# A change to a kernel

A Trainium2 kernel in raw Bass. Each change is traced through the code before it is run; then its result is given, and at the end why.

## The inputs

From the reference program:

~~~python
kernel_name = 'mk_early_fusion_d2_tok_img768_r4_841083'
~~~

The reference program's inputs, by name, type and shape:

~~~text
x: float32 [64, 3, 64, 64]
txt: float32 [64, 32, 192]
L0_tok_conv_w: float32 [192, 3, 16, 16]
L0_tok_conv_b: float32 [192]
L0_tok_pos_table: float32 [1024, 192]
L0_attn_ln1_w: float32 [192]
L0_attn_ln1_b: float32 [192]
L0_attn_ln2_w: float32 [192]
L0_attn_ln2_b: float32 [192]
L0_attn_decay: float32 [192]
L0_attn_first: float32 [192]
L0_attn_Wk_a: float32 [192, 192]
L0_attn_Wv_a: float32 [192, 192]
L0_attn_Wr_a: float32 [192, 192]
L0_attn_Wo_a: float32 [192, 192]
L0_attn_Wk_f: float32 [768, 192]
L0_attn_Wv_f: float32 [192, 768]
L0_attn_Wr_f: float32 [192, 192]
L0_ffn_w_fc: float32 [768, 192]
L0_ffn_b_fc: float32 [768]
L0_ffn_w_proj: float32 [192, 768]
L0_ffn_b_proj: float32 [192]
L0_ffn_alpha_e: float32 [3]
L0_ffn_alpha_r: float32 [3]
L1_attn_w_in: float32 [576, 192]
L1_attn_w_out: float32 [192, 192]
L1_ffn_router_w: float32 [8, 192]
L1_ffn_w1: float32 [8, 512, 192]
L1_ffn_w2: float32 [8, 192, 512]
~~~

## The kernel

This version passes the check below. Parts that the changes do not touch are left out, as marked.

~~~python
from contextlib import ExitStack
import numpy as np
import concourse.bass as bass
from concourse import mybir
# ... lines 5 to 10 stand in the diff
RMAX = bass.bass_isa.ReduceOp.max
RADD = bass.bass_isa.ReduceOp.add
P = 128
B, T, C = 64, 48, 192
TP, TX = 16, 32
HC = C // 2
NG, GB = 8, 8
GT = GB * T
NT = 3 * NG
KC = 768 // P
HID = 768
HCH = HID // P
ROWS = GB + GB // 2
TS = T + 1
EPS = 1e-5
NEG = -1e38
NH, DH = 12, 16
# ... lines 28 to 33 stand in the diff
NS = NP // 2
SETW = 2 * NH * T
BIAS_NAMES = ("conv_b",)
class Straight:
    def __init__(self, sem):
        self.sem, self.n = sem, 0
    def on(self, eng):
        self.eng = eng
        return self
    def did(self, ins):
        self.n += 1
        ins.then_inc(self.sem, 1)
    def settle(self):
        self.eng.wait_ge(self.sem, self.n)
class Steps:
    def __init__(self, eng, sem, per=0):
        self.eng, self.sem, self.per, self.base, self.n = eng, sem, per, 0, 0
    def turn(self, i):
        assert self.n in (0, self.per)
        self.base, self.n = i * self.per, 0
    def did(self, ins):
        self.n += 1
        ins.then_inc(self.sem, 1)
    def settle(self):
        self.eng.wait_ge(self.sem, self.base + self.n)
    def end(self):
        assert self.n == self.per, (self.n, self.per)
def bcast(ap, n, at):
    v = ap.unsqueeze(at)
# ... lines 63 to 75 stand in the diff
        H = sb("H", [P, NT, C])
        ident = sb("ident", [P, P])
        identb = sb("identb", [P, P], BF16)
        neghalf = sb("neghalf", [P, 16])
        stat = sb("stat", [P, 3, 6])
# ... lines 81 to 83 left out
        def norm(v, steps, src, dst, var_ready, rstd_ready, count, ready=None):
# ... lines 85 to 93 left out
            for j in range(3):
                ins = v.tensor_scalar(dst[:, j, :], src[:, j, :], mv[:, j, 0:1], rstd[:, j:j + 1],
                                      ALU.subtract, ALU.mult)
                if ready is None:
                    steps.did(ins)
                else:
                    ins.then_inc(ready, 1)
        def rsqrt(g, var_ready, rstd_ready, count):
# ... lines 102 to 108 stand in the diff
            MX = sb("MX", [P, 16], F32, att)
            wout = sb("wout", [HC, 2, C], BF16, att)
            Vi = sb("Vi", [P, NP, C], BF16, att)
            stage = ExitStack()
            with stage:
# ... lines 114 to 116 left out
                with real:
# ... lines 118 to 120 left out
                    ffn_and_project(nc, straight, passed, a, sem, sb, PS, H, ident, norm, rsqrt, Q, K, V, MX, SC, Qp, Kp)
                    quantise_qkv(nc, straight, passed, a, sem, sb, PS, SC, Q, K, V, Qp, Kp, Vi, wout, MX)
# ... lines 123 to 126 left out
                score_maximum(nc, straight, passed, sem, sb, PS, SC, Qp, Kp, Qs, Ks)
                softmax_rows(nc, straight, passed, sem, sb, PS, SC, Qp, Kp, Qs, Ks, E, RS)
                CTX = sb("CTX", [P, NP, C], F32, stage)
                context(nc, straight, passed, sem, sb, PS, SC, identb, E, RS, Vi, CTX)
                Y = E[:, 0:4, :].rearrange("p a n -> p (a n)").rearrange("p (j c) -> p j c", c=C)
                R = E[:, 4:8, :].rearrange("p a n -> p (a n)").rearrange("p (j c) -> p j c", c=C)
                project_out(nc, straight, passed, sem, sb, PS, SC, H, identb, norm, rsqrt, CTX, wout, Y, R)
# ... lines 134 to 144 stand in the diff
        def sb(name, shape, dt=F32):
            return sb_(name, shape, dt, scope)
        s = {n: sem("p2_" + n) for n in (
            "weights", "set_ready", "var", "rstd", "norm", "turned_f", "turned_g", "xf", "xg", "up", "gelu",
            "down", "h3", "qk", "qk_in", "v", "v_in", "f_dve", "g_dve", "m_dve", "wmaxes", "wmax_all",
            "zeros")}
        w0 = sb("w0", [HC, 2, HID])
        w1 = sb("w1", [P, HCH, C])
# ... lines 153 to 177 left out
        with nc.Block() as block:
            @block.sync
            def _(sp):
                def load(dst, src):
                    sp.dma_start(dst, src).then_inc(s["weights"], 16)
# ... lines 183 to 193 left out
            def _(gp):
                for x in (Qp, Kp):
                    gp.memset(x[:, :, :].rearrange("p c n -> p (c n)").bitcast(F32), 0.0).then_inc(s["zeros"], 1)
                gp.wait_ge(s["wmaxes"], 1)
                gp.partition_all_reduce(wmax[:, 1:2], wmax[:, 0:1], P, RMAX).then_inc(s["wmax_all"], 1)
                with gp.Fori(0, 2 * NG) as n:
                    rsqrt(gp, s["var"], s["rstd"], n + 1)
            @block.vector
            def _(v):
# ... lines 203 to 206 left out
                v.wait_ge(s["weights"], 16 * NW)
# ... lines 208 to 257 left out
                v.tensor_scalar(win[:, :, :], win[:, :, :], -MAGIC, None, ALU.add).then_inc(s["set_ready"], 1)
# ... lines 259 to 272 left out
                def norm_project(g, first=False):
                    proj.turn(g)
                    v.wait_ge(s["down"], g + 1)
# ... lines 276 to 285 left out
                def largest(g, behind):
                    maxima.turn(g)
                    v.wait_ge(s["norm"], (g + behind) * 6 + 6)
# ... lines 289 to 316 left out
            def _(pe):
                pe.wait_ge(s["set_ready"], 1)
                def turn(src, dst, turned):
                    for c in range(2):
                        for j in range(3):
                            mm = pe.transpose(dst[0:HC, c, j * P:(j + 1) * P], src[:, j, c * HC:(c + 1) * HC],
                                              ident[:, :])
                    mm.then_inc(turned, 1)
# ... lines 325 to 399 left out
def seen(eng, held):
    eng.sem_inc(held, 1)
(S_WIN, S_WOUT, S_Q, S_K, S_V, S_X, S_SCORE, S_ATT, S_CTX, S_Y, S_RN) = range(11)
class Scales:
    def __init__(self, v, steps, table):
        self.v, self.st, self.t = v, steps, table
    def col(self, k):
        return self.t[:, k:k + 1]
    def op(self, dst, src, s1, s2, op0, op1=None):
        if op1 is None:
            ins = self.v.tensor_scalar(self.col(dst), self.col(src), s1, None, op0)
        else:
            ins = self.v.tensor_scalar(self.col(dst), self.col(src), s1, s2, op0, op1)
# ... lines 413 to 417 left out
def quantise_qkv(nc, straight, passed, a, sem, sb_, PS, SC, Q, K, V, Qp, Kp, Vi, wout, MX):
    scope = ExitStack()
    with scope:
        def sb(name, shape, dt=F32):
            return sb_(name, shape, dt, scope)
# ... lines 423 to 442 left out
            def _(gp):
                gp.wait_ge(s["maxes"], 1)
                gp.partition_all_reduce(MX[:, 8:13], MX[:, 0:5], P, RMAX).then_inc(s["all"], 1)
# ... lines 446 to 490 left out
def score_maximum(nc, straight, passed, sem, sb_, PS, SC, Qp, Kp, Qs, Ks):
    scope = ExitStack()
# ... lines 493 to 498 left out
            def _(sp):
                for buf in range(2):
                    stage_qk(sp, Qp, Kp, Qs, Ks, buf, buf, s)
                with sp.Fori(1, NG // 2) as i:
                    for buf in range(2):
                        sp.wait_ge(s["used"], i * 2 + buf - 1)
                        stage_qk(sp, Qp, Kp, Qs, Ks, i * 2 + buf, buf, s)
# ... lines 506 to 520 left out
            def _(gp):
                gp.wait_ge(s["maxes"], 1)
                gp.partition_all_reduce(m[:, 3:4], m[:, 0:1], P, RMAX).then_inc(s["all"], 1)
# ... lines 524 to 528 left out
                loop = Steps(v, s["loop_dve"], 4)
# ... lines 530 to 552 left out
def softmax_rows(nc, straight, passed, sem, sb_, PS, SC, Qp, Kp, Qs, Ks, E, RS):
    scope = ExitStack()
    with scope:
        def sb(name, shape, dt=F32):
            return sb_(name, shape, dt, scope)
# ... lines 558 to 564 left out
            def _(sp):
                for buf in range(2):
                    stage_qk(sp, Qp, Kp, Qs, Ks, buf, buf, s)
                with sp.Fori(1, NG // 2) as i:
                    for buf in range(2):
                        sp.wait_ge(s["used"], i * 2 + buf - 1)
                        stage_qk(sp, Qp, Kp, Qs, Ks, i * 2 + buf, buf, s)
            @block.tensor
            def _(pe):
                with pe.Fori(0, NG // 2) as i:
                    for buf in range(2):
                        pe.wait_ge(s["staged%d" % buf], i * 32 + 32)
                        for half in range(2):
                            score_matmuls(pe, PS, Qs, Ks, buf, half).then_inc(s["scores"], 1)
                        pe.wait_ge(s["scores"], i * 4 + buf * 2 + 2)
                        pe.sem_inc(s["used"], 1)
                        pe.wait_ge(s["free"], i * 4 + buf * 2 + 2)
# ... lines 582 to 631 left out
def context(nc, straight, passed, sem, sb_, PS, SC, identb, E, RS, Vi, CTX):
    scope = ExitStack()
    with scope:
        def sb(name, shape, dt=F32):
            return sb_(name, shape, dt, scope)
# ... lines 637 to 643 left out
        with nc.Block() as block:
            @block.sync
            def _(sp):
                def stage(g):
                    for r0, r1, q0, w in ((0, PP, 0, 0), (0, T, 64, 1), (64, PP, 0, 1)):
                        sp.dma_start(Vs[r0:r1, w, :, :], Vi[q0:q0 + r1 - r0, bass.ds(g * 4, 4), :]
                                     ).then_inc(s["staged"], 16)
                stage(0)
                with sp.Fori(1, NG) as g:
                    sp.wait_ge(s["ctx"], g * 1)
                    stage(g)
# ... lines 655 to 665 left out
            def _(pe):
                with pe.Fori(0, NG) as g:
# ... lines 668 to 680 left out
                    for q in range(4):
                        pe.wait_ge(s["at"], g * 4 + q + 1)
                        seen(pe, passed)
                        for j in range(4):
                            for c in range(3):
                                for e in range(2):
                                    o, k, par = 64 * (j % 2), (j // 2) * 3 + c, j % 2
# ... lines 688 to 697 left out
            def _(act):
                with act.Fori(0, NG) as g:
                    for q in range(4):
                        act.wait_ge(s["turned"], g * 4 + q + 1)
# ... lines 702 to 704 left out
                    for par in range(2):
                        act.activation(CTX[0:PP, bass.ds(g * 4, 4), par * HC:(par + 1) * HC],
                                       PS[0:PP, 4 + par, 0:4 * HC].rearrange("p (q n) -> p q n", q=4),
                                       ACT.Identity).then_inc(s["ctx_in" if par else "free"], 1)
            @block.vector
            def _(v):
# ... lines 711 to 713 left out
                loop = Steps(v, s["loop_dve"], 1)
# ... lines 715 to 732 left out
                v.wait_ge(s["all"], 1)
# ... lines 734 to 740 left out
def project_out(nc, straight, passed, sem, sb_, PS, SC, H, identb, norm, rsqrt, CTX, wout, Y, R):
    scope = ExitStack()
    with scope:
        def sb(name, shape, dt=F32):
            return sb_(name, shape, dt, scope)
        s = {n: sem("p7_" + n) for n in ("loop_dve", "cf", "ci", "turned", "cT", "y", "y_in", "max", "var",
# ... lines 747 to 751 left out
        hn = sb("hn7", [P, 3, C])
        m = sb("m7", [P, 4])
        LOOP = 10
        with nc.Block() as block:
            @block.gpsimd
            def _(gp):
                with gp.Fori(0, NG) as g:
                    rsqrt(gp, s["var"], s["rstd"], g + 1)
                gp.wait_ge(s["maxes"], 1)
                gp.partition_all_reduce(m[:, 2:3], m[:, 0:1], P, RMAX).then_inc(s["all"], 1)
            @block.scalar
            def _(act):
                with act.Fori(0, NG) as g:
                    act.activation(cf[0:PP, :, :], CTX[0:PP, bass.ds(g * 4, 4), :], ACT.Identity,
                                   scale=SC[0:PP, 16:17], bias=SC[0:PP, 17:18]).then_inc(s["cf"], 1)
                    act.wait_ge(s["turned"], g + 1)
# ... lines 768 to 780 left out
            def _(pe):
                with pe.Fori(0, NG) as g:
# ... lines 783 to 789 left out
                    mm.then_inc(s["turned"], 1)
# ... lines 791 to 798 left out
            def _(v):
# ... lines 800 to 804 left out
                loop = Steps(v, s["loop_dve"], LOOP)
                with v.Fori(0, NG) as g:
                    loop.turn(g)
                    v.wait_ge(s["cf"], g + 1)
                    v.tensor_scalar(Ci[0:PP, :, :], cf[0:PP, :, :], -MAGIC, None, ALU.add).then_inc(s["ci"], 1)
# ... lines 810 to 812 left out
                    v.wait_ge(s["norm"], g * 3 + 3)
# ... lines 814 to 818 left out
                    v.tensor_reduce(m[:, 1:2],
                                    PS[:, 2:4, :].rearrange("p k (j c) -> p (k j) c", c=256)[:, 0:3, 0:C],
                                    AX.XY, ALU.max, apply_absolute_value=True).then_inc(s["max"], 1)
# ... lines 822 to 827 left out
                v.wait_ge(s["all"], 1)
# ... lines 829 to 834 left out
def batch_norm(nc, straight, passed, sem, sb_, PS, SC, H, Y, R):
    scope = ExitStack()
    with scope:
        def sb(name, shape, dt=F32):
            return sb_(name, shape, dt, scope)
        s = {n: sem("p8_" + n) for n in ("ones", "r", "mean", "centred", "square", "var", "vard", "pow",
                                         "maxes", "all", "pool")}
        ones = sb("ones8", [P, P])
        SQ = sb("SQ", [P, NT, C])
# ... lines 844 to 851 stand in the diff
                gp.memset(ones[:, :], 1.0 / (B * T)).then_inc(s["ones"], 1)
                gp.memset(nhalf[:, :], -0.5).then_inc(s["pool"], 1)
                gp.wait_ge(s["pool"], 1)
                gp.wait_ge(s["vard"], 1)
                gp.tensor_tensor(out=vr[:, :], in0=vr[:, :], in1=nhalf[:, :], op=ALU.pow).then_inc(s["pow"], 1)
                gp.wait_ge(s["maxes"], 1)
                gp.partition_all_reduce(m[:, 1:2], m[:, 0:1], P, RMAX).then_inc(s["all"], 1)
            @block.scalar
            def _(act):
                for k in range(NQ):
                    act.wait_ge(s["centred"], k + 1)
                    act.activation(SQ[:, k * QT:(k + 1) * QT, :], R[:, k * QT:(k + 1) * QT, :], ACT.Square
                                   ).then_inc(s["square"], 1)
            @block.tensor
            def _(pe):
                pe.wait_ge(s["ones"], 1)
                for n, (src, ready, done) in enumerate(((R, "r", "mean"), (SQ, "square", "var"))):
                    for k in range(NT):
                        if k % QT == 0:
                            pe.wait_ge(s[ready], k // QT + 1)
                        mm = pe.matmul(PS[:, n, 0:C], ones[:, :], src[:, k, :], start=k == 0, stop=k == NT - 1)
                    mm.then_inc(s[done], 1)
            @block.vector
            def _(v):
# ... lines 876 to 885 left out
                v.wait_ge(s["r"], NQ)
# ... lines 887 to 892 left out
                v.wait_ge(s["centred"], NQ)
# ... lines 894 to 898 left out
                v.wait_ge(s["all"], 1)
                st.did(v.tensor_scalar(SC[:, S_RN:S_RN + 1], m[:, 1:2], 1e-8, 1.0 / QMAX, ALU.max, ALU.mult))
                st.settle()
                sc.inverse(16, S_RN)
                st.did(v.tensor_scalar(R[:, :, :], R[:, :, :], SC[:, 16:17], MAGIC, ALU.mult, ALU.add))
                st.settle()
                st.did(v.tensor_scalar(R[:, :, :], R[:, :, :], -MAGIC, SC[:, S_RN:S_RN + 1], ALU.add, ALU.mult))
# ... lines 906 to 918 stand in the diff
        hn = sb("hn9", [P, 3, C])
# ... lines 920 to 951 stand in the diff
                        for j in range(3):
                            mm = pe.transpose(PS[0:HC, c, j * P:(j + 1) * P], hn[:, j, c * HC:(c + 1) * HC],
                                              ident[:, :])
                    mm.then_inc(s["turned"], 1)
                    pe.wait_ge(s["xs"], g * 2 + 2)
                    for j in range(3):
                        for c in range(2):
# ... lines 959 to 964 stand in the diff
                    act.wait_ge(s["turned"], g + 1)
                    for c in range(2):
# ... lines 967 to 975 stand in the diff
                    loop.did(v.tensor_scalar(hx[:, :, :], H[:, bass.ds(g * 3, 3), :], 1.0, None, ALU.mult))
                    loop.settle()
                    norm(v, loop, hx, hn, s["var"], s["rstd"], g + 1, s["norm"])
                    v.wait_ge(s["logits"], g + 1)
# ... lines 980 to 982 left out
                    v.tensor_tensor(lg[:, :, :], z, bcast(t3[:, 0, :], NE, 2), ALU.subtract
                                    ).then_inc(s["shifted"], 1)
                    v.wait_ge(s["exp"], g + 1)
                    loop.did(v.tensor_reduce(t3[:, 1, :], ex[:, :, :], AX.X, ALU.add))
                    loop.settle()
                    loop.did(v.reciprocal(t3[:, 2, :], t3[:, 1, :]))
                    loop.settle()
# ... lines 990 to 1001 stand in the diff
                for t in range(NT):
                    st.did(v.max(top[:, t, :], PR[:, t, :]))
                st.settle()
                for t in range(NT):
# ... lines 1006 to 1026 stand in the diff
                st.did(v.reciprocal(den[:, :], den[:, :]))
# ... lines 1028 to 1125 stand in the diff
        def sb(name, shape, dt=F32):
            return sb_(name, shape, dt, scope)
        px = sb("px", [P, KC, P])
        tb = sb("tb", [P, 2, C])
# ... lines 1130 to 1142 left out
        x0 = sb("x0", [P, 3, C])
        hn = sb("hn", [P, 3, C])
        hT = sb("hT", [HC, 2, GT])
# ... lines 1146 to 1164 left out
        x1 = sb("x1", [P, 3, C])
# ... lines 1166 to 1169 left out
        def rows(ps):
            return ps.rearrange("p k (r t) -> p (k r) t", t=64)
        def flat(ap):
            return ap.rearrange("p r t -> p (r t)")
# ... lines 1174 to 1183 left out
        with nc.Block() as block:
            @block.sync
            def _(sp):
                def load(dst, src):
                    sp.dma_start(dst, src).then_inc(s["weights"], 16)
# ... lines 1189 to 1208 left out
            def _(gp):
# ... lines 1210 to 1224 left out
                def front(g):
# ... lines 1226 to 1232 left out
                    gp.tensor_tensor(out=flat(E2[:, :, :]), in0=flat(KK[:, :, :]),
                                     in1=M[:, 1:1 + 2 * ROWS * TS], op=ALU.subtract).then_inc(s["d2"], 1)
# ... lines 1235 to 1253 left out
            def _(pe):
                pe.wait_ge(s["weights"], 16 * NW)
                pe.wait_ge(s["consts"], 1)
                def turn(src, ready, turned):
                    pe.wait_ge(*ready)
                    for c in range(2):
                        for j in range(3):
                            mm = pe.transpose(psT[0:HC, c, j * P:(j + 1) * P],
                                              src[:, j, c * HC:(c + 1) * HC], ident[:, :])
                    mm.then_inc(turned, 1)
# ... lines 1264 to 1281 left out
                def project(g):
                    pe.wait_ge(s["y"], g * 2 + 2)
                    for j, (Y, r0, nr) in enumerate(((YP, 0, 8), (YX, 0, 4), (YX, 4, 4))):
                        Y = Y[:, :, :]
                        up = Y[:, r0:r0 + nr, :].rearrange("p r t -> p (r t)")
# ... lines 1287 to 1333 left out
            def _(act):
                def load(dst, src):
                    act.dma_start(dst, src).then_inc(s["weights"], 16)
# ... lines 1337 to 1368 left out
                def turned(g):
# ... lines 1370 to 1379 left out
                def gates(g):
# ... lines 1381 to 1397 left out
            def _(v):
# ... lines 1399 to 1401 left out
                v.wait_ge(s["weights"], 16 * NW)
# ... lines 1403 to 1415 left out
                loop = Steps(v, s["loop_dve"], FRONT_DVE)
                back = Steps(v, s["back_dve"], BACK_DVE)
                def front(g):
# ... lines 1419 to 1432 left out
                    v.tensor_tensor(flat(E1[:, :, :]), flat(E1[:, :, :]), M[:, 1:1 + 2 * ROWS * TS],
                                    ALU.subtract).then_inc(s["e1"], 1)
# ... lines 1435 to 1474 left out
                def mixed(g):
# ... lines 1476 to 1480 left out
                    v.tensor_tensor(xh[:, :, :], x1[:, :, :], hc[:, :, :], ALU.add).then_inc(s["hc_free"], 1)
                def finish(g):
                    v.wait_ge(s["down"], g + 1)
# ... lines 1484 to 1499 left out
def _layouts(np_, i):
# ... lines 1501 to 1522 left out
    t["alpha_r"] = i["L0_ffn_alpha_r"].reshape(1, 3)
    t["b_fc"] = i["L0_ffn_b_fc"].reshape(HCH, P).T
    t["b_proj"] = i["L0_ffn_b_proj"].reshape(1, C)
    widths = np_.array([r * e for e in EMBEDS for r in RATIOS])
# ... lines 1527 to 1535 stand in the diff
def kernel(**inputs):
    import numpy as _np
    import concourse.bacc as _bacc
    from concourse import mybir as _mybir
    from concourse.bass_utils import run_bass_kernel_spmd as _run
    nc = _bacc.Bacc("TRN2", target_bir_lowering=False, num_devices=1)
    laid = _layouts(_np, {n: _np.asarray(v) for n, v in inputs.items()})
# ... lines 1543 to 1549 stand in the diff
    got[:, 0:TP] = o[:, 0].reshape(B, TP, C)
    got[:, TP:T] = o[:, 1:3].reshape(B, TX, C)
    return got
~~~

## The check

Each version is built for the chip and then run in the instruction-level simulator with its race detector on. The run must end, and the outputs must be finite and agree with the reference within bounds. A version can fail by a data race, a semaphore race, a deadlock, NaN or inf, wrong values, a read of memory that it has not written, or a refusal by the build. The simulator fills memory that was never written with NaN and refuses most reads of bytes that still belong to an earlier tile.

## Change 1, to the kernel above

~~~diff
--- before.py
+++ after.py
@@ -5,6 +5,7 @@
 F32 = mybir.dt.float32
 BF16 = mybir.dt.bfloat16
 U32 = mybir.dt.uint32
+I32 = mybir.dt.int32
 ALU = mybir.AluOpType
 ACT = mybir.ActivationFunctionType
 AX = mybir.AxisListType
@@ -28,6 +29,9 @@
 MAGIC = 12582912.0
 EMBEDS, RATIOS = (96, 144, 192), (2, 3, 4)
 NE, ID = 8, 512
+NQ = 4
+QT = NT // NQ
+NBLK = 2 * B * T // P + NE - 1
 QMAX = 127.0
 NP = B // 2
 PP = 112
@@ -63,13 +67,27 @@
     shape = list(v.shape)
     shape[at] = n
     return v.broadcast_to(shape)
-def program(nc, a, out):
+def program(nc, a, out, X_rows, Y_rows):
     ctx = ExitStack()
     with ctx:
         def sb(name, shape, dt=F32, scope=ctx):
             return scope.enter_context(nc.sbuf_tensor(name, shape, dt))
         def sem(name):
             return ctx.enter_context(nc.semaphore(name))
+        class EarlySems:
+            def __enter__(self):
+                self.scope, self.all = ExitStack(), []
+                return self
+            def __call__(self, name):
+                self.all.append(self.scope.enter_context(nc.semaphore(name)))
+                return self.all[-1]
+            def __exit__(self, *_):
+                with nc.Block() as block:
+                    @block.gpsimd
+                    def _(gp):
+                        for x in self.all:
+                            gp.sem_clear(x)
+                self.scope.close()
         PS = ctx.enter_context(nc.psum_tensor("PS", [P, 8, 512], F32))
         straight = Straight(sem("straight"))
         passed = sem("passed")
@@ -102,7 +120,8 @@
             g.wait_ge(var_ready, count)
             g.tensor_tensor(out=rstd[:, :], in0=varp[:, :], in1=neghalf[:, 0:3],
                             op=ALU.pow).then_inc(rstd_ready, 1)
-        embed_and_mix(nc, straight, passed, a, sem, sb, PS, H, ident, identb, neghalf, norm, rsqrt)
+        with EarlySems() as early:
+            embed_and_mix(nc, straight, passed, a, early, sb, PS, H, ident, identb, neghalf, norm, rsqrt)
         att = ExitStack()
         with att:
             SC = sb("SC", [P, 24], F32, att)
@@ -134,11 +153,14 @@
                 batch_norm(nc, straight, passed, sem, sb, PS, SC, H, Y, R)
         moe = ExitStack()
         with moe:
-            XT = sb("XT", [HC, 2, B * T], F32, moe)
-            G = sb("G", [P, NT, NE], F32, moe)
-            route(nc, straight, passed, a, sem, sb, PS, H, ident, norm, rsqrt, XT, G)
-            experts(nc, straight, passed, a, sem, sb, PS, H, XT, G)
-        nc_out(nc, sem, H, out)
+            GK = sb("GK", [P, 2, NT], F32, moe)
+            slots = sb("slots", [P, 2, NT], U32, moe)
+            owner = sb("owner", [P, NBLK], I32, moe)
+            W1 = sb("W1", [HC, NE * 2, ID], F32, moe)
+            W2 = sb("W2", [P, NE * 4, C], F32, moe)
+            route(nc, straight, passed, a, sem, sb, PS, H, ident, norm, rsqrt, W1, W2, GK, slots, owner, X_rows)
+            experts(nc, sem, sb, PS, ident, W1, W2, owner, X_rows, Y_rows)
+            combine(nc, passed, sem, sb, H, GK, slots, Y_rows, out)
 def ffn_and_project(nc, straight, passed, a, sem, sb_, PS, H, ident, norm, rsqrt, Q, K, V, MX, SC, Qp, Kp):
     scope = ExitStack()
     with scope:
@@ -844,8 +866,6 @@
         vr = sb("vr", [P, C])
         nhalf = sb("nhalf8", [P, C])
         m = sb("m8", [P, 2])
-        NQ = 4
-        QT = NT // NQ
         with nc.Block() as block:
             @block.gpsimd
             def _(gp):
@@ -906,13 +926,14 @@
                 st.settle()
                 st.did(v.tensor_tensor(H[:, :, :], H[:, :, :], R[:, :, :], ALU.add))
                 st.settle()
-def route(nc, straight, passed, a, sem, sb_, PS, H, ident, norm, rsqrt, XT, G):
+def route(nc, straight, passed, a, sem, sb_, PS, H, ident, norm, rsqrt, W1, W2, GK, slots, owner, X_rows):
     scope = ExitStack()
     with scope:
         def sb(name, shape, dt=F32):
             return sb_(name, shape, dt, scope)
         s = {n: sem("p9_" + n) for n in ("weights", "var", "rstd", "norm", "turned", "xs", "kept", "logits",
-                                         "shifted", "exp", "loop_dve", "part", "importance")}
+                                         "shifted", "exp", "loop_dve", "part", "importance", "experts",
+                                         "zero", "cleared", "chosen", "ranks", "slots", "sent")}
         rw = sb("rw", [HC, 2, NE])
         iota8 = sb("iota8", [P, NE])
         hx = sb("hx9", [P, 3, C])
@@ -920,32 +941,64 @@
         xs = sb("xs9", [HC, 2, GT])
         lg = sb("lg", [P, 3, NE])
         ex = sb("ex9", [P, 3, NE])
-        t3 = sb("t3", [P, 4, 3])
+        t3 = sb("t3", [P, 3, 3])
         PR = sb("PR", [P, NT, NE])
         top = sb("top", [P, NT, 8])
         idx = sb("idx", [P, NT, 8], U32)
         idf = sb("idf", [P, NT, 8])
         one = sb("one9", [P, 2, NT, NE])
         imp = sb("imp", [P, 2, NE])
+        G = sb("G", [P, NT, NE])
+        XN = sb("XN", [P, NT, C])
+        zero = sb("zero", [P, C])
+        tri = sb("tri", [P, P])
+        ones = sb("ones9", [P, P])
+        blocks = sb("blocks", [P, NBLK])
+        sel = sb("sel", [P, NT, NE])
+        tot = sb("tot", [P, NE, NT])
+        incl = sb("incl", [P, NE, NT])
+        off = sb("off", [P, NE, NT])
+        goon = sb("goon", [P, NE, NT])
+        nb = sb("nb", [P, 4, NE])
+        pick = sb("pick", [P, 2, NT, NE])
+        slf = sb("slf", [P, 2, NT])
+        own = sb("own", [P, NBLK, NE])
+        ownf = sb("ownf", [P, NBLK])
         den = sb("den9", [P, NT])
-        LOOP = 13
+        LOOP = 11
         with nc.Block() as block:
             @block.sync
             def _(sp):
                 sp.dma_start(rw[:, :, :], a["router"]).then_inc(s["weights"], 16)
                 sp.dma_start(iota8[:, :], a["iota8"].to_broadcast([P, NE])).then_inc(s["weights"], 16)
+                sp.dma_start(tri[:, :], a["tri"]).then_inc(s["weights"], 16)
+                sp.dma_start(blocks[:, :], a["blocks"].to_broadcast([P, NBLK])).then_inc(s["weights"], 16)
+                sp.wait_ge(s["zero"], 1)
+                sp.dma_start(X_rows.rearrange("(p b) c -> p b c", p=P), bcast(zero[:, :], NBLK, 1)
+                             ).then_inc(s["cleared"], 16)
+                sp.dma_start(W1[:, :, :], a["w1"]).then_inc(s["experts"], 16)
+                sp.dma_start(W2[:, :, :], a["w2"]).then_inc(s["experts"], 16)
+                sp.wait_ge(s["experts"], 32)
             @block.gpsimd
             def _(gp):
                 with gp.Fori(0, NG) as g:
                     rsqrt(gp, s["var"], s["rstd"], g + 1)
-                    gp.wait_ge(s["xs"], g * 2 + 2)
+                    gp.wait_ge(s["norm"], g * 3 + 3)
                     seen(gp, passed)
-                    gp.tensor_copy(XT[:, :, bass.ds(g * GT, GT)], xs[:, :, :]).then_inc(s["kept"], 1)
+                    gp.tensor_copy(XN[:, bass.ds(g * 3, 3), :], hn[:, :, :]).then_inc(s["kept"], 1)
                 gp.wait_ge(s["part"], 1)
                 gp.partition_all_reduce(imp[:, 1, :], imp[:, 0, :], P, RADD).then_inc(s["importance"], 1)
+                gp.wait_ge(s["slots"], 1)
+                gp.wait_ge(s["cleared"], 16)
+                gp.wait_ge(s["kept"], NG)
+                for t in range(NT):
+                    for k in range(2):
+                        gp.indirect_dma_start(X_rows, bass.IndirectOffsetOnAxis(slots[:, k, t:t + 1], 0),
+                                              XN[:, t, :], None).then_inc(s["sent"], 16)
+                gp.wait_ge(s["sent"], 16 * 2 * NT)
             @block.tensor
             def _(pe):
-                pe.wait_ge(s["weights"], 32)
+                pe.wait_ge(s["weights"], 64)
                 with pe.Fori(0, NG) as g:
                     pe.wait_ge(s["norm"], g * 3 + 3)
                     for c in range(2):
@@ -959,6 +1012,11 @@
                             mm = pe.matmul(PS[:, 2, j * NE:(j + 1) * NE], xs[:, c, j * P:(j + 1) * P], rw[:, c, :],
                                            start=c == 0, stop=c == 1)
                     mm.then_inc(s["logits"], 1)
+                pe.wait_ge(s["chosen"], 1)
+                for n, w in enumerate((tri, ones)):
+                    mm = pe.matmul(PS[:, 3 + n, 0:NT * NE], w[:, :], sel[:, :, :].rearrange("p t e -> p (t e)"),
+                                   start=True, stop=True)
+                mm.then_inc(s["ranks"], 1)
             @block.scalar
             def _(act):
                 with act.Fori(0, NG) as g:
@@ -967,9 +1025,13 @@
                         act.activation(xs[:, c, :], PS[0:HC, c, 0:GT], ACT.Identity).then_inc(s["xs"], 1)
                     act.wait_ge(s["shifted"], g + 1)
                     act.activation(ex[:, :, :], lg[:, :, :], ACT.Exp).then_inc(s["exp"], 1)
-                    act.wait_ge(s["kept"], g + 1)
             @block.vector
             def _(v):
+                st = straight.on(v)
+                v.memset(zero[:, :], 0.0).then_inc(s["zero"], 1)
+                st.did(v.memset(ones[:, :], 1.0))
+                st.did(v.memset(goon[:, :, 1:NT], 1.0))
+                st.did(v.memset(goon[:, :, 0:1], 0.0))
                 loop = Steps(v, s["loop_dve"], LOOP)
                 with v.Fori(0, NG) as g:
                     loop.turn(g)
@@ -990,12 +1052,9 @@
                     loop.did(v.tensor_tensor(PR[:, bass.ds(g * 3, 3), :], ex[:, :, :], bcast(t3[:, 2, :], NE, 2),
                                              ALU.mult))
                     loop.settle()
-                    v.wait_ge(s["norm"], g * 3 + 3)
-                    loop.did(v.memset(t3[:, 3, 0:1], 0.0))
-                    loop.did(v.memset(t3[:, 3, 1:2], 0.0))
+                    v.wait_ge(s["kept"], g + 1)
+                    seen(v, passed)
                     loop.end()
-                st = straight.on(v)
-                st.did(v.memset(idf[:, 0, 0:1], 0.0))
                 v.wait_ge(s["loop_dve"], LOOP * NG)
                 v.tensor_reduce(imp[:, 0, :], PR[:, :, :].rearrange("p t e -> p e t"), AX.X, ALU.add
                                 ).then_inc(s["part"], 1)
@@ -1006,21 +1065,64 @@
                     st.did(v.max_index(idx[:, t, :], top[:, t, :], PR[:, t, :]))
                 st.settle()
                 st.did(v.tensor_copy(idf[:, :, :], idx[:, :, :]))
-                v.wait_ge(s["importance"], 1)
-                st.did(v.tensor_scalar(imp[:, 0, :], imp[:, 1, :], -1.0, 1.0 - 0.9, ALU.add, ALU.mult))
-                st.settle()
-                st.did(v.tensor_scalar(imp[:, 0, :], imp[:, 0, :], 1.0, 0.01, ALU.add, ALU.add))
-                st.settle()
-                st.did(v.reciprocal(imp[:, 1, :], imp[:, 0, :]))
-                v.wait_ge(s["weights"], 32)
+                v.wait_ge(s["weights"], 64)
                 for k in range(2):
                     st.did(v.tensor_tensor(one[:, k, :, :], bcast(iota8[:, :], NT, 1),
                                            idf[:, :, k:k + 1].broadcast_to([P, NT, NE]), ALU.is_equal))
                 st.settle()
-                st.did(v.tensor_tensor(one[:, 0, :, :], one[:, 0, :, :], one[:, 1, :, :], ALU.add))
+                v.tensor_tensor(sel[:, :, :], one[:, 0, :, :], one[:, 1, :, :], ALU.add).then_inc(s["chosen"], 1)
+                v.wait_ge(s["ranks"], 1)
+                st.did(v.tensor_copy(tot[:, :, :], PS[:, 4, 0:NT * NE].rearrange("p (t e) -> p e t", e=NE)))
+                st.settle()
+                def flat(x):
+                    return x.rearrange("p e t -> p (e t)")
+                st.did(v.tensor_tensor_scan(flat(incl[:, :, :]), flat(goon[:, :, :]), flat(tot[:, :, :]), 0.0,
+                                            ALU.mult, ALU.add))
+                st.settle()
+                st.did(v.tensor_scalar(nb[:, 0, :], incl[:, :, NT - 1], 1.0 / P, (P - 1) / P - 0.5 + 0.5 / P,
+                                       ALU.mult, ALU.add))
+                st.did(v.tensor_tensor(off[:, :, :], incl[:, :, :], tot[:, :, :], ALU.subtract))
+                st.settle()
+                st.did(v.tensor_scalar(nb[:, 1, :], nb[:, 0, :], MAGIC, None, ALU.add))
+                st.settle()
+                st.did(v.tensor_scalar(nb[:, 0, :], nb[:, 1, :], -MAGIC, None, ALU.add))
+                st.settle()
+                st.did(v.tensor_tensor_scan(nb[:, 2, :], ones[:, 0:NE], nb[:, 0, :], 0.0, ALU.mult, ALU.add))
+                st.settle()
+                st.did(v.tensor_tensor(nb[:, 3, :], nb[:, 2, :], nb[:, 0, :], ALU.subtract))
+                st.settle()
+                st.did(v.scalar_tensor_tensor(off[:, :, :], bcast(nb[:, 3, :], NT, 2), float(P), off[:, :, :],
+                                              ALU.mult, ALU.add))
+                st.settle()
+                st.did(v.tensor_tensor(off[:, :, :], off[:, :, :],
+                                       PS[:, 3, 0:NT * NE].rearrange("p (t e) -> p e t", e=NE), ALU.add))
+                st.settle()
+                for k in range(2):
+                    st.did(v.tensor_tensor(pick[:, k, :, :], one[:, k, :, :],
+                                           off[:, :, :].rearrange("p e t -> p t e"), ALU.mult))
+                st.settle()
+                for k in range(2):
+                    st.did(v.tensor_reduce(slf[:, k, :], pick[:, k, :, :], AX.X, ALU.add))
+                st.settle()
+                v.tensor_copy(slots[:, :, :], slf[:, :, :]).then_inc(s["slots"], 1)
+                st.did(v.tensor_tensor(own[:, :, :], bcast(blocks[:, :], NE, 2), bcast(nb[:, 2, :], NBLK, 1),
+                                       ALU.is_ge))
+                st.settle()
+                st.did(v.tensor_reduce(ownf[:, :], own[:, :, :], AX.X, ALU.add))
+                st.settle()
+                st.did(v.tensor_scalar(ownf[:, :], ownf[:, :], float(NE - 1), None, ALU.min))
+                st.settle()
+                st.did(v.tensor_copy(owner[:, :], ownf[:, :]))
+                v.wait_ge(s["importance"], 1)
+                st.did(v.tensor_scalar(imp[:, 0, :], imp[:, 1, :], -1.0, 1.0 - 0.9, ALU.add, ALU.mult))
+                st.settle()
+                st.did(v.tensor_scalar(imp[:, 0, :], imp[:, 0, :], 1.0, 0.01, ALU.add, ALU.add))
+                st.settle()
+                st.did(v.reciprocal(imp[:, 1, :], imp[:, 0, :]))
+                st.settle()
                 st.did(v.tensor_tensor(PR[:, :, :], PR[:, :, :], bcast(imp[:, 1, :], NT, 1), ALU.mult))
                 st.settle()
-                st.did(v.tensor_tensor(PR[:, :, :], PR[:, :, :], one[:, 0, :, :], ALU.mult))
+                st.did(v.tensor_tensor(PR[:, :, :], PR[:, :, :], sel[:, :, :], ALU.mult))
                 st.settle()
                 st.did(v.tensor_reduce(den[:, :], PR[:, :, :], AX.X, ALU.add))
                 st.settle()
@@ -1028,98 +1130,164 @@
                 st.settle()
                 st.did(v.tensor_tensor(G[:, :, :], PR[:, :, :], bcast(den[:, :], NE, 2), ALU.mult))
                 st.settle()
-def experts(nc, straight, passed, a, sem, sb_, PS, H, XT, G):
+                for k in range(2):
+                    st.did(v.tensor_tensor(pick[:, k, :, :], one[:, k, :, :], G[:, :, :], ALU.mult))
+                st.settle()
+                for k in range(2):
+                    st.did(v.tensor_reduce(GK[:, k, :], pick[:, k, :, :], AX.X, ALU.add))
+                st.settle()
+def experts(nc, sem, sb_, PS, ident, W1, W2, owner, X_rows, Y_rows):
     scope = ExitStack()
     with scope:
         def sb(name, shape, dt=F32):
             return sb_(name, shape, dt, scope)
-        s = {n: sem("p10_" + n) for n in ("w0", "w1", "up", "silu", "down", "acc", "gates")}
-        w1s = sb("w1s", [HC, 2, 2, ID])
-        w2s = sb("w2s", [P, 2, 4, C])
-        hb = sb("hb", [P, 2, 4, 512])
-        Ge = sb("Ge", [P, 2, NT])
-        NB = B * T // 512
+        s = {n: sem("p10_" + n) for n in ("x0", "x1", "turned", "xT", "up", "silu", "h_turned", "hT", "down", "y",
+                                          "y_out0", "y_out1")}
+        xb = sb("xb", [P, 2, C])
+        xT = sb("xT10", [HC, 2, 2, P])
+        h = sb("h10", [P, 2, ID])
+        hT = sb("hT10", [P, 2, ID])
+        yb = sb("yb", [P, 2, C])
+        def steps(eng, step, first, last):
+            for b in range(first):
+                step(b, b % 2, b // 2)
+            with eng.Fori(first // 2, last // 2) as i:
+                for par in range(2):
+                    step(i * 2 + par, par, i)
+            for b in range(last, NBLK):
+                step(b, b % 2, b // 2)
+        def static(b):
+            return isinstance(b, int)
         with nc.Block() as block:
             @block.sync
             def _(sp):
-                def load(e, buf):
-                    sp.dma_start(w1s[:, buf, :, :], a["w1"][bass.ds(e, 1)].rearrange("e p c n -> p (e c) n")
-                                 ).then_inc(s["w%d" % buf], 16)
-                    sp.dma_start(w2s[:, buf, :, :], a["w2"][bass.ds(e, 1)].rearrange("e p c n -> p (e c) n")
-                                 ).then_inc(s["w%d" % buf], 16)
-                load(0, 0)
-                load(1, 1)
-                with sp.Fori(1, NE // 2) as i:
-                    for buf in range(2):
-                        sp.wait_ge(s["down"], (i * 2 + buf - 1) * NB)
-                        load(i * 2 + buf, buf)
+                def load(b, par, n):
+                    if not static(b) or b >= 2:
+                        sp.wait_ge(s["turned"], b - 1)
+                    sp.dma_start(xb[:, par, :], X_rows[bass.ds(b * P, P), :]).then_inc(s["x%d" % par], 16)
+                steps(sp, load, 2, NBLK - 1)
+            @block.gpsimd
+            def _(gp):
+                def store(b, par, n):
+                    gp.wait_ge(s["y"], b + 1)
+                    gp.dma_start(Y_rows[bass.ds(b * P, P), :], yb[:, par, :]).then_inc(s["y_out%d" % par], 16)
+                steps(gp, store, 2, NBLK - 1)
+                for par in range(2):
+                    gp.wait_ge(s["y_out%d" % par], 16 * ((NBLK + 1 - par) // 2))
             @block.tensor
             def _(pe):
-                with pe.Fori(0, NE // 2) as i:
-                    for buf in range(2):
-                        e = i * 2 + buf
-                        pe.wait_ge(s["w%d" % buf], i * 32 + 32)
-                        def up(b):
-                            for m in range(4):
-                                if b:
-                                    pe.wait_ge(s["silu"], (e * NB + b - 1) * 4 + m + 1)
-                                for c in range(2):
-                                    mm = pe.matmul(PS[:, m, :], w1s[:, buf, c, m * P:(m + 1) * P],
-                                                   XT[:, c, b * 512:(b + 1) * 512], start=c == 0, stop=c == 1)
-                                mm.then_inc(s["up"], 1)
-                        def down(b):
-                            pe.wait_ge(s["silu"], (e * NB + b + 1) * 4)
-                            if b >= 2:
-                                pe.wait_ge(s["acc"], e * NB + b - 1)
-                            for t in range(4):
-                                for m in range(4):
-                                    mm = pe.matmul(PS[:, 4 + 2 * (b % 2) + t // 2, (t % 2) * 256:(t % 2) * 256 + C],
-                                                   hb[:, b % 2, m, t * P:(t + 1) * P], w2s[:, buf, m, :],
-                                                   start=m == 0, stop=m == 3)
-                            mm.then_inc(s["down"], 1)
-                        up(0)
-                        for b in range(1, NB):
-                            up(b)
-                            down(b - 1)
-                        down(NB - 1)
-                        pe.wait_ge(s["acc"], (e + 1) * NB)
+                def turn(b, par, n):
+                    pe.wait_ge(s["x%d" % par], n * 16 + 16)
+                    for c in range(2):
+                        mm = pe.transpose(PS[0:HC, par, c * P:(c + 1) * P], xb[:, par, c * HC:(c + 1) * HC],
+                                          ident[:, :])
+                    mm.then_inc(s["turned"], 1)
+                def up(b, par, e):
+                    pe.wait_ge(s["xT"], b + 1)
+                    for c in range(2):
+                        mm = pe.matmul(PS[:, 2 + par, :], xT[:, par, c, :],
+                                       W1[:, bass.ds(e * 2 + c, 1), :].rearrange("p a n -> p (a n)"),
+                                       start=c == 0, stop=c == 1)
+                    mm.then_inc(s["up"], 1)
+                def turn_hidden(b, par):
+                    pe.wait_ge(s["silu"], b + 1)
+                    for m in range(4):
+                        mm = pe.transpose(PS[:, 4 + par, m * P:(m + 1) * P], h[:, par, m * P:(m + 1) * P],
+                                          ident[:, :])
+                    mm.then_inc(s["h_turned"], 1)
+                def down(b, par, e):
+                    pe.wait_ge(s["hT"], b + 1)
+                    if not static(b) or b >= 2:
+                        pe.wait_ge(s["y"], b - 1)
+                    for m in range(4):
+                        mm = pe.matmul(PS[:, 6 + par, 0:C], hT[:, par, m * P:(m + 1) * P],
+                                       W2[:, bass.ds(e * 4 + m, 1), :].rearrange("p a n -> p (a n)"),
+                                       start=m == 0, stop=m == 3)
+                    mm.then_inc(s["down"], 1)
+                def expert(b):
+                    return pe.value_load(owner[0:1, bass.ds(b, 1)], min_val=0, max_val=NE - 1)
+                def step(b, par, n):
+                    turn_hidden(b, par)
+                    if not static(b) or b + 1 < NBLK:
+                        up(b + 1, 1 - par, expert(b + 1))
+                    down(b, par, expert(b))
+                    if not static(b) or b + 2 < NBLK:
+                        turn(b + 2, par, n + 1)
+                turn(0, 0, 0)
+                turn(1, 1, 0)
+                up(0, 0, expert(0))
+                steps(pe, step, 2, NBLK - 3)
             @block.scalar
             def _(act):
-                with act.Fori(0, NE // 2) as i:
-                    for buf in range(2):
-                        e = i * 2 + buf
-                        for b in range(NB):
-                            for m in range(4):
-                                act.wait_ge(s["up"], (e * NB + b) * 4 + m + 1)
-                                if b >= 2 and m == 0:
-                                    act.wait_ge(s["down"], e * NB + b - 1)
-                                act.activation(hb[:, b % 2, m, :], PS[:, m, :], ACT.Silu).then_inc(s["silu"], 1)
-                        act.wait_ge(s["down"], (e + 1) * NB)
+                def taken(b, par, n):
+                    act.wait_ge(s["turned"], b + 1)
+                    if not static(b) or b >= 2:
+                        act.wait_ge(s["up"], b - 1)
+                    act.activation(xT[:, par, :, :], PS[0:HC, par, 0:2 * P].rearrange("p (c n) -> p c n", c=2),
+                                   ACT.Copy).then_inc(s["xT"], 1)
+                def silu(b, par, n):
+                    act.wait_ge(s["up"], b + 1)
+                    if not static(b) or b >= 2:
+                        act.wait_ge(s["h_turned"], b - 1)
+                    act.activation(h[:, par, :], PS[:, 2 + par, :], ACT.Silu).then_inc(s["silu"], 1)
+                def step(b, par, n):
+                    silu(b - 1, 1 - par, n)
+                    taken(b, par, n)
+                taken(0, 0, 0)
+                taken(1, 1, 0)
+                silu(0, 0, 0)
+                silu(1, 1, 0)
+                taken(2, 0, 1)
+                silu(2, 0, 1)
+                taken(3, 1, 1)
+                with act.Fori(2, (NBLK - 1) // 2) as i:
+                    for par in range(2):
+                        step(i * 2 + par, par, i)
+                step(NBLK - 1, 0, NBLK // 2)
+                silu(NBLK - 1, 0, NBLK // 2)
             @block.vector
             def _(v):
-                with v.Fori(0, NE // 2) as i:
-                    for buf in range(2):
-                        e = i * 2 + buf
-                        v.tensor_scalar(Ge[:, buf, :].unsqueeze(2), G[:, :, bass.ds(e, 1)], 1.0, None, ALU.mult
-                                        ).then_inc(s["gates"], 1)
-                        v.wait_ge(s["gates"], e + 1)
-                        for b in range(NB):
-                            v.wait_ge(s["down"], e * NB + b + 1)
-                            for t in range(4):
-                                k = b * 4 + t
-                                ins = v.scalar_tensor_tensor(
-                                    H[:, k, :], PS[:, 4 + 2 * (b % 2) + t // 2, (t % 2) * 256:(t % 2) * 256 + C],
-                                    Ge[:, buf, k:k + 1], H[:, k, :], ALU.mult, ALU.add)
-                            ins.then_inc(s["acc"], 1)
-                        v.wait_ge(s["acc"], (e + 1) * NB)
-def nc_out(nc, sem, H, out):
-    stored = sem("stored")
-    with nc.Block() as block:
-        @block.sync
-        def _(sp):
-            sp.dma_start(out[:, 0:NT // 2, :], H[:, 0:NT // 2, :]).then_inc(stored, 16)
-            sp.dma_start(out[:, NT // 2:, :], H[:, NT // 2:, :]).then_inc(stored, 16)
-            sp.wait_ge(stored, 32)
+                def step(b, par, n):
+                    v.wait_ge(s["h_turned"], b + 1)
+                    if not static(b) or b >= 2:
+                        v.wait_ge(s["down"], b - 1)
+                    v.tensor_copy(hT[:, par, :], PS[:, 4 + par, :]).then_inc(s["hT"], 1)
+                    v.wait_ge(s["down"], b + 1)
+                    if not static(b) or b >= 2:
+                        v.wait_ge(s["y_out%d" % par], n * 16)
+                    v.tensor_copy(yb[:, par, :], PS[:, 6 + par, 0:C]).then_inc(s["y"], 1)
+                steps(v, step, 2, NBLK - 1)
+def combine(nc, passed, sem, sb_, H, GK, slots, Y_rows, out):
+    scope = ExitStack()
+    with scope:
+        s = {n: sem("p11_" + n) for n in ["rows%d" % q for q in range(NQ)] + ["added", "stored"]}
+        yk = sb_("yk", [P, 2, NT, C], F32, scope)
+        with nc.Block() as block:
+            @block.gpsimd
+            def _(gp):
+                for q in range(NQ):
+                    for t in range(q * QT, (q + 1) * QT):
+                        for k in range(2):
+                            gp.indirect_dma_start(yk[:, k, t, :], None, Y_rows,
+                                                  bass.IndirectOffsetOnAxis(slots[:, k, t:t + 1], 0)
+                                                  ).then_inc(s["rows%d" % q], 16)
+            @block.vector
+            def _(v):
+                for q in range(NQ):
+                    v.wait_ge(s["rows%d" % q], 16 * 2 * QT)
+                    for k in range(2):
+                        for t in range(q * QT, (q + 1) * QT):
+                            ins = v.scalar_tensor_tensor(H[:, t, :], yk[:, k, t, :], GK[:, k, t:t + 1], H[:, t, :],
+                                                         ALU.mult, ALU.add)
+                        ins.then_inc(s["added"], 1)
+                        v.wait_ge(s["added"], 2 * q + k + 1)
+            @block.sync
+            def _(sp):
+                for q in range(NQ):
+                    sp.wait_ge(s["added"], 2 * q + 2)
+                    sp.dma_start(out[:, q * QT:(q + 1) * QT, :], H[:, q * QT:(q + 1) * QT, :]
+                                 ).then_inc(s["stored"], 16)
+                sp.wait_ge(s["stored"], 16 * NQ)
 def embed_and_mix(nc, straight, passed, a, sem, sb_, PS, H, ident, identb, neghalf, norm, rsqrt):
     scope = ExitStack()
     with scope:
@@ -1527,9 +1695,11 @@
     t["hmask"] = (np_.arange(HID).reshape(HCH, P).T[:, :, None] < widths).astype(np_.float32)
     t["cut"] = (np_.arange(P)[:, None] < EMBEDS[1] - HC).astype(np_.float32)
     t["iota8"] = np_.arange(NE, dtype=np_.float32).reshape(1, NE)
+    t["tri"] = np_.triu(np_.ones((P, P), np_.float32), 1)
+    t["blocks"] = np_.arange(NBLK, dtype=np_.float32).reshape(1, NBLK)
     t["router"] = fold(i["L1_ffn_router_w"])
-    t["w1"] = i["L1_ffn_w1"].transpose(0, 2, 1).reshape(NE, 2, HC, ID).transpose(0, 2, 1, 3)
-    t["w2"] = i["L1_ffn_w2"].transpose(0, 2, 1).reshape(NE, 4, P, C).transpose(0, 2, 1, 3)
+    t["w1"] = i["L1_ffn_w1"].transpose(0, 2, 1).reshape(NE * 2, HC, ID).transpose(1, 0, 2)
+    t["w2"] = i["L1_ffn_w2"].transpose(0, 2, 1).reshape(NE * 4, P, C).transpose(1, 0, 2)
     df = np_.stack([i["L0_attn_decay"], i["L0_attn_first"]])
     t["decfirst"] = np_.stack([df[:, 0:P], np_.concatenate([df[:, P:C], df[:, P:C]], 1)], 2).transpose(1, 0, 2)
     return {n: np_.ascontiguousarray(v) for n, v in t.items()}
@@ -1543,7 +1713,8 @@
     a = {n: nc.dram_tensor("in_" + n, v.shape, _mybir.dt.from_np(v.dtype), kind="ExternalInput").ap()
          for n, v in laid.items()}
     out = nc.dram_tensor("out_dram", (P, NT, C), F32, kind="ExternalOutput").ap()
-    program(nc, a, out)
+    rows = [nc.dram_tensor(n, (NBLK * P, C), F32, kind="Internal").ap() for n in ("x_rows", "y_rows")]
+    program(nc, a, out, *rows)
     r = _run(nc, [{"in_" + n: v for n, v in laid.items()}], core_ids=[0])
     o = r.results[0]["out_dram"].reshape(P, NG, 3, C).transpose(1, 2, 0, 3)
     got = _np.empty((B, T, C), _np.float32)
~~~

### Trace

1. Hunks in order.
   - I32, `NQ=4`, `QT=6`, `NBLK = 6144/128 + 7 = 55`.
   - `EarlySems` wraps `embed_and_mix`.
   - The `moe` scope holds `GK`, `slots`, `owner`, `W1`, `W2`.
   - `route`: 8 semaphores added; `XN` kept by gpsimd; rank matmuls in banks 3 and 4; slot arithmetic; scatter to `X_rows`; `LOOP` 13 to 11.
   - `experts` rewritten per block over all 8 banks.
   - `combine` replaces `nc_out`.
   - Host layouts and two internal DRAM tensors added.

2. `EarlySems`. Could an increment land after `gp.sem_clear(x)`? The clear sits in its own `nc.Block()`, entered after `embed_and_mix` has closed its block, and the semaphores are released after the clearing block ends. Whether each unwaited last increment is settled rests on the block's end and on omitted lines. Nothing printed shows an increment crossing it.

3. Route loop. Does dropping `act.wait_ge(s["kept"])` free `xs` early? gpsimd no longer reads `xs`; it reads `hn` after `norm >= g*3+3`. The vector engine rewrites `hn` in trip g+1 only after `kept >= g+1`: trip 0 waits 1, trip 7 waits 8. PE's reads of `xs` in trip g end at `logits`, which the vector engine awaits before it feeds `norm` for g+1, and only then can `turned` reach g+2 for ScalarE. `xs` is safe. The two memsets leave, so 13-2 = 11 counted steps, matching `loop.end()` and `LOOP * NG`.

4. Memsets before the loop. `ones` is read by PE after `chosen`. `chosen` is attached to an operation issued after several `st.settle()` calls whose counts include the `ones` memset, so it has landed. `tri` is covered by `weights >= 64`, four loads of 16. `goon` is likewise settled before the scan. `zero` has its own semaphore, awaited by sync.

5. Ranks. `triu(...,1)[k,m]` is 1 for k<m, so bank 3 gives the count on earlier partitions; bank 4 gives the column total. The output is 192 fp32 columns, within a bank. `ranks` is on the last matmul, and matmuls complete in order. The scan in e-major order resets where `goon` is 0 at t=0, so `incl` is inclusive over t and `incl - tot` is exclusive.

6. Block counts: x = incl/128 + 127/128 - 0.5 + 1/256 = incl/128 + 0.49609. incl=0 rounds to 0; 128 gives 1.496, so 1; 129 gives 1.504, so 2. This is a ceiling. The greatest sum is floor((6144+8*127)/128) = 55, which fits `NBLK`. `owner` counts experts whose inclusive end is at most b and caps at 7. Slots stay below 7040, exact in fp32, and each is unique, so the duplicate-index hazard that the Trainium skill gives for indirect scatters in "DMA: Bandwidth & Descriptors" does not arise.

7. Scatter. `X_rows` is zeroed by one DMA (128 x 55 runs); gpsimd waits `cleared >= 16`, `slots >= 1` and `kept >= 8` before the first scatter. All 48 scatters share `sent`; the single wait is for 768, the full total, so no partial count is trusted. Destination rows are disjoint. Sync also holds until `experts >= 32`, so `W1` and `W2` are in before `experts` begins. `owner` and `GK` are followed by a final `st.settle()`.

8. Expert loop indices. Sync, gpsimd and vector run 0, 1, then i=1..26 (blocks 2..53), then 54. PE runs 0, 1, i=1..25 (2..51), then 52, 53, 54; at 52 it turns 54, at 53 it calls `up(54)`, at 54 neither. ScalarE: taken 0,1; silu 0,1; taken 2; silu 2; taken 3; i=2..26 gives silu 3..52 with taken 4..53; then silu 53, taken 54, silu 54. Every block occurs once.

9. Is there a deadlock at the start? `up(0)` needs taken(0). Step 0: `turn_hidden(0)` after silu(0); `up(1)` after taken(1), issued before silu(0). `down(0)` after the vector copy; `turn(2)` follows. Then silu(1) and taken(2) can go. Step 1: `up(2)`, `down(1)`, `turn(3)` release silu(2) and taken(3). In a middle trip b=20, ScalarE does silu(19), released by `up(19)` in PE step 18, then taken(20), released by `turn(20)` later in step 18. No cycle. Last: silu(54) needs `up(54)` from step 53, which needs taken(54) from `turn(54)` in step 52. This ends.

10. Buffer reuse. `xb`: load(b) waits `turned >= b-1`, so turn(b-2) is done. `xT`: `up >= b-1`. `h`: `h_turned >= b-1`. `hT`: `down >= b-1`. `yb`: `y_out >= n*16`, n earlier stores of that parity. Final store waits are 16*28 and 16*27; even blocks number 28, odd 27. Only one DMA per parity semaphore is in flight.

11. PSUM. Banks par, 2+par, 4+par, 6+par. turn(b+2) follows `up(b)`, which waited for `xT >= b+1`, so the read of bank par has ended. `up(b+1)` on bank 3-par follows `silu >= b+1`, covering silu(b-1). `turn_hidden(b)` follows `down(b-2)`, which waited for `hT >= b-1`. `down(b)` waits `y >= b-1`. No same-bank overlap. The PSUM page's collision rule is met by these waits.

12. Operands. Matmul K=96 with 512 columns, K=128 with 192. Host `w1` index e*2+c and `w2` index e*4+m match the slices. The expert index from `value_load` is bounded 0..7, so indices reach 15 and 31. GpSimd touches no PSUM; every DMA that the change adds is SBUF to or from DRAM without a cast.

13. `combine`. All 55 blocks of `Y_rows` are written and awaited before the gathers. `rows%d` is awaited at 192 = 16*12. The k=1 pass over `H` waits for the k=0 pass; sync waits 2, 4, 6, 8 before storing each quarter. `stored` is awaited at 64.

14. Space: `W1` 32 KiB, `W2` 24 KiB, `H` and `XN` 18 KiB each, `yk` 36 KiB in a later scope; far from the limit.

15. Weighing: the counts, banks and arithmetic close. The riskiest new access is the scatter into `X_rows`, closed by `gp.wait_ge(s["cleared"], 16)` and `gp.wait_ge(s["sent"], 16 * 2 * NT)`. Residual doubt lies in the early semaphore clears and the register loads on PE. The forecast is a pass.

Verdict before the run: it passes the check (chance of passing: 77 in 100).

### Result

The version failed with a data race.

~~~text
RaceCondition: Single-core race (core 0)
READ(idf) without proper synchronization with prior op WRITE(idf) which is DVE instruction #1244, but this READ is only synchronized with DVE instructions through #1243.
Prior Instruction I-3521 : DVE TensorCopy wait:S[straight]>=172 out=[dt.float32@idf_set:[[192, 128], [1, 192]]] in=[dt.uint32@idx_set:[[192, 128], [1, 192]]]  update:S[straight]++1
Current Instruction I-3523 : DVE TensorTensor wait:S[p9_weights]>=64 out=[dt.float32@one9_set:[[384, 128], [1, 192]]] in=[dt.float32@iota8_set:[[8, 128], [0, 24], [1, 8]], dt.float32@idf_set:[[192, 128], [8, 24], [0, 8]]] op=AluOpType.is_equal  update:S[straight]++1
~~~

## Trying a fix

The prior instruction, I-3521, is DVE #1244, `st.did(v.tensor_copy(idf[:, :, :], idx[:, :, :]))`. It waits for `straight` >= 172, the settle before it, and adds one to `straight` when done. The current instruction, I-3523, is the first `ALU.is_equal`. It waits only for `p9_weights` >= 64, the four input loads, so nothing covers #1244 and its coverage ends at #1243. Before the change, `st.settle()` calls after the `imp` operations stood between the copy and the comparisons. The change moved that `imp` run to after `owner`, and those settles went with it. A repair must order the comparisons after the copy, with a wait or an explicit drain. One `st.settle()` directly after the copy covers both comparisons. The other moved or new vector reads printed in `route` follow a settle or a semaphore chain.

~~~diff
--- before.py
+++ after.py
@@ -1066,4 +1066,5 @@
                 st.settle()
                 st.did(v.tensor_copy(idf[:, :, :], idx[:, :, :]))
+                st.settle()
                 v.wait_ge(s["weights"], 64)
                 for k in range(2):
~~~

The added settle waits for `straight` >= 173, which includes the copy's increment, before either comparison reads `idf`. It adds no increment and no space, and the awaited increment comes from an instruction already issued, so no later count shifts and no deadlock arises. The remaining risk is a second fault behind the first: slot arithmetic, scatters, register loads in `experts` and gathers had not yet been proved by the stopped run. Chance of passing: 85 in 100.

The patched version passed the check.

The pass confirms that the missing wait was the fault, and that nothing behind it fails the check; the patched version was not run on a chip. The added `st.settle()` cures the fault. It gives up no part of the change, and the next vector instruction needs `idf` anyway. Placed after `v.wait_ge(s["weights"], 64)`, ahead of the `for k in range(2):` loop, it would give the same order.

## Why change 1 failed

The Trainium skill's "VectorE: DVE Perf Modes" gives the rule: program order and DRAIN do not make a same-engine read-after-write safe. Before the change, the settles among the `imp` operations protected `idf`, since `Straight.settle` waits for every counted operation. The page measured stale reads of a `[P,1]` scalar and of a tile's tail; this reader starts at the first column of `idf`, so its outcome on a chip is not settled.

The trace in hindsight. No step visited the `idf` producer and its new neighbour. Step 1 reduces the area to "slot arithmetic". It also miscounts: the diff adds seven semaphores to `route` (`experts`, `zero`, `cleared`, `chosen`, `ranks`, `slots`, `sent`), not eight, though this has no part in the fault. Step 4 checks `ones`, `tri`, `goon` and `zero`, then step 5 begins at the rank matmuls, past the two `one[:, k, :, :]` operations that feed `sel`. Step 4 leans on the `st.settle()` calls before `chosen`, without asking which operation follows the last one ahead of those two operations.

The removed `importance` lines were not listed with the settles they carried. Reading the context line `st.did(v.tensor_copy(idf[:, :, :], idx[:, :, :]))` against the next vector operation would have shown the gap.

Step 15's "the counts, banks and arithmetic close" claimed more than was checked, and placed the residual doubt on the early clears and PE register loads. The patched version passed with both unchanged, and with the scatter that step 15 called the riskiest access. The forecast of a pass was false for want of one vector wait.

To carry over. When a block of vector operations is moved elsewhere, list the `settle()` calls that leave with it. Then check each result written before the gap against its first reader after it, since a wait on a DMA semaphore orders two vector instructions only where the DMA itself was made to wait for the first.
